# A change to a kernel

A Trainium2 kernel in raw Bass. Each change is traced through the code before it is run; then its result is given, and at the end why.

## The inputs

The reference program's inputs, by name, type and shape:

~~~text
L0_attn_x: float32 [4, 2048, 256]
L0_attn_sin: float32 [1369, 16]
L0_attn_cos: float32 [1369, 16]
L0_attn_w_qkv: float32 [256, 768]
L0_attn_b_qkv: float32 [768]
L0_attn_w_proj: float32 [256, 256]
L0_attn_b_proj: float32 [256]
L0_ffn_w_gate: float32 [704, 256]
L0_ffn_w_up: float32 [704, 256]
L0_ffn_w_down: float32 [256, 704]
~~~

## The kernel

This version passes the check below. Parts that the changes do not touch are left out, as marked.

~~~python
from contextlib import ExitStack
import concourse.bass as bass
from concourse import mybir
F32 = mybir.dt.float32
BF16 = mybir.dt.bfloat16
I32 = mybir.dt.int32
ALU = mybir.AluOpType
ACT = mybir.ActivationFunctionType
AX = mybir.AxisListType
P = 128
B, N, C = 4, 2048, 256
H, DH = 16, 16
HALF = DH // 2
G = B * H
ROPE = 1369
PRE = N - ROPE
FF = 704
FH = FF // 2
BLK = 16
CT = C // P
CHUNK = 512
CHUNKS = N // CHUNK
NCH = B * CHUNKS
KT = N // P
TILES = B * KT
SCALE = 0.25
EPS = 1e-5
PARTS = 3
STACK = 6 * DH
ROWS = STACK + PARTS
UNROLL = 4
FK = [(0, 128), (128, 128), (256, FH - 256)]
BELOW = 1.0 + 2.0 ** -22
# ... lines 34 to 41 stand in the diff
    def __init__(self, eng, i):
        self.eng, self.i, self.products = eng, i, {}
    def __mul__(self, k):
        if k not in self.products:
            self.products[k] = self.eng.snap(self.i * k)
        return self.products[k]
class At:
    def __init__(self, i, c):
        self.i, self.c, self.u = i, c, c % UNROLL
    def times(self, k, plus=0):
        return self.i * (UNROLL * k) + (self.c * k + plus)
    def back(self, steps):
        return At(self.i, self.c - steps)
    def static(self, c):
        return isinstance(self.i, int) and self.c == c
    def quad(self, k, plus=0):
        return self.i * k + (self.c // UNROLL * k + plus)
def wait_after(eng, sem, value):
    if not isinstance(value, int) or value > 0:
        eng.wait_ge(sem, value)
def run_steps(eng, total, stages):
    longest = max(lag for lag, _ in stages)
    first = -(-(longest + UNROLL) // UNROLL) * UNROLL
    last = total // UNROLL * UNROLL
    def straight(s):
        for lag, fn in stages:
            if 0 <= s - lag < total:
                fn(At(0, s - lag))
    if last - first < UNROLL:
        first = last = total + longest
    for s in range(first):
        straight(s)
    if last > first:
        with eng.Fori(0, (last - first) // UNROLL) as register:
            i = Turn(eng, register)
            for u in range(UNROLL):
                for lag, fn in stages:
# ... lines 79 to 91 stand in the diff
    with ctx:
        def sb(name, shape, dt=F32):
            return ctx.enter_context(nc.sbuf_tensor(name, shape, dt))
# ... lines 95 to 101 stand in the diff
        v_all = sb("v_all", [P, B * H * KT * DH])
        wgT = sb("wgT", [P, CT, FF])
        wuT = sb("wuT", [P, CT, FF])
        wdT = sb("wdT", [P, 6, C])
        wp = sb("wp", [P, CT, C])
        bp_bc = sb("bp_bc", [P, C])
# ... lines 108 to 111 left out
        def carve():
            at = [0]
            def take(words, pattern=None, dt=F32, **dims):
                a = arena[:, at[0]:at[0] + words]
                at[0] += words
                assert at[0] <= arena_words
                if dt != F32:
                    a = a.bitcast(dt)
                return a.rearrange(pattern, **dims) if pattern else a
            return take
        take = carve()
# ... lines 123 to 131 left out
        bqk = take(4)
        bv_bc = take(C)
        WB = (6 * C + 6 * C + 2 * FF) // BLK
        take = carve()
        w_nat = take(WB * BLK)
        w_xn = take(WB * BLK)
        w_m = take(WB * BLK)
        w_am, w_sc, w_inv = take(WB), take(WB), take(WB)
        take = carve()
        qs = [take(N // 2, dt=BF16) for _ in range(4)]
        ks = [take(N // 2, dt=BF16) for _ in range(4)]
        pt = [take(N) for _ in range(2)]
        vs = [take(KT * 32, "p (t d) -> p t d", t=KT) for _ in range(2)]
        ost = [take(CHUNK) for _ in range(2)]
        mx = [take(KT * CHUNKS, "p (q c) -> p q c", c=CHUNKS) for _ in range(2)]
# ... lines 147 to 153 stand in the diff
        y_r = [take(C) for _ in range(4)]
        x1_r = [take(C) for _ in range(4)]
        xh_r = [take(C) for _ in range(4)]
        xm_r = [take(C) for _ in range(2)]
        xhT_r = [take(C, "p (c t) -> p c t", c=CT) for _ in range(2)]
        y2_r = [take(C) for _ in range(4)]
# ... lines 160 to 163 left out
        sum1, sum2, var1, var2 = (take(4) for _ in range(4))
        x_am, x_sc, x_inv = ([take(C // BLK) for _ in range(2)] for _ in range(3))
        h_am, h_sc, h_inv = ([take(FF // BLK) for _ in range(2)] for _ in range(3))
        hh_r = [v_all[:, i * FF:(i + 1) * FF] for i in range(4)]
        hm_r = [v_all[:, (4 + i) * FF:(5 + i) * FF] for i in range(2)]
        e_r = [v_all[:, (6 + i) * FF:(7 + i) * FF] for i in range(2)]
# ... lines 170 to 178 stand in the diff
        qk_psum, qk_out, v_psum, v_out = (sem(n) for n in ("qk_psum", "qk_out", "v_psum", "v_out"))
        rot_ready, rotsin, t1_done, qr_done, p1_done, r1_done, p2_done, parts_ready = (sem(n) for n in (
# ... lines 181 to 192 stand in the diff
        y2_done, y2_step, std2_done, ln2_step, o_done = (sem(n) for n in ("y2_done", "y2_step", "std2_done", "ln2_step", "o_done"))
        wg_n = w_nat[:, 0:6 * C].rearrange("p (r c) -> p r c", c=C)
        wu_n = w_nat[:, 6 * C:12 * C].rearrange("p (r c) -> p r c", c=C)
        wd_n = w_nat[:, 12 * C:].rearrange("p (r f) -> p r f", f=FF)
        LEFT = FF - 5 * P
        block = ctx.enter_context(nc.Block())
        @block.sync
        def _(sp):
            for dst, src in ((wg_n, w_gate), (wu_n, w_up)):
                sp.dma_start(dst[:, 0:5, :], src[0:5 * P, :].rearrange("(r p) c -> p r c", p=P)).then_inc(wffn_in, 16)
# ... lines 203 to 216 left out
            def load_x(n):
                wait_after(sp, v_psum, n.times(2, -2))
                sp.dma_start(xt[n.u % 2], xT.rearrange("(c p) t -> p c t", p=P)[:, :, bass.ds(n.times(CHUNK), CHUNK)]
                             ).then_inc(xt_in[n.u % 2], 16)
            def store_parts(n):
                sp.wait_ge(parts_ready, n.times(1, 1))
                for j in range(PARTS):
                    dst = qk_dram[n.quad(1)].rearrange("m j s h d t -> j (s h d) m t")
                    sp.dma_start(dst[j, :, :, n.u * CHUNK:(n.u + 1) * CHUNK], part[n.u % 2][:, j]
                                 ).then_inc(parts_out[n.u % 2], 16)
# ... lines 227 to 260 stand in the diff
            with sp.Fori(1, B) as b:
                with sp.Fori(0, KT // 4) as q:
                    for c in range(4):
                        load_tile(b, q, c)
        @block.tensor
        def _(pe):
# ... lines 267 to 269 left out
            for nat in (wg_n, wu_n):
                for ct in range(CT):
                    for r0, nr in ((0, 4), (4, 2)):
                        wait_after(pe, wt_out, n - 3)
                        for r in range(r0, r0 + nr):
                            rows = min(P, FF - r * P)
                            mm = nc.tensor.transpose(ps[:, n % 4, (r - r0) * P:(r - r0) * P + rows],
# ... lines 277 to 289 left out
            def project(n):
                p = n.u % 2
                pe.wait_ge(xt_in[p], n.quad(32, 16 * (n.u // 2 + 1)))
                for m in range(4):
                    wait_after(pe, qk_out, n.times(4, m - 3))
                    for c in range(CT):
                        mm = nc.tensor.matmul(ps[:, m, :], wqk[:, c, m * P:(m + 1) * P], xt[p][:, c],
                                              start=(c == 0), stop=(c == CT - 1))
                    mm.then_inc(qk_psum, 1)
                for v in range(2):
                    wait_after(pe, v_out, n.times(2, v - 1))
                    for t in range(2):
                        for c in range(CT):
                            mm = nc.tensor.matmul(ps[:, 4 + v, t * C:(t + 1) * C],
                                                  xt[p][:, c, (2 * v + t) * P:(2 * v + t + 1) * P], wv[:, c],
                                                  start=(c == 0), stop=(c == CT - 1))
                    mm.then_inc(v_psum, 1)
            run_steps(pe, NCH, [(0, project)])
            pe.wait_ge(b_const, 2)
# ... lines 309 to 327 stand in the diff
            def t_tile(g, kb, qb):
# ... lines 329 to 375 stand in the diff
            pe.wait_ge(s_done, G * TILES_S)
            def proj(n):
                pe.wait_ge(att_n, n.times(1, 1))
                wait_after(pe, y_done, n.times(1))
                for ct in range(CT):
                    mm = nc.tensor.matmul(ps[:, 0, 0:C], at_r[n.u][:, ct], wp[:, ct], start=(ct == 0), stop=(ct == CT - 1))
                mm.then_inc(proj_psum, 1)
            def xT_tile(n):
                pe.wait_ge(xh_done, n.times(1, 1))
                wait_after(pe, hT_out, n.times(2, -4))
                for ct in range(CT):
                    mm = nc.tensor.transpose(ps[:, 1, ct * P:(ct + 1) * P], xh_r[n.u][:, ct * P:(ct + 1) * P], ident[:, :])
                mm.then_inc(xhT_psum, 1)
            def gate_up(n):
                pe.wait_ge(xhT_out, n.times(1, 1))
                for hf in range(2):
                    wait_after(pe, h_done, n.times(2, hf - 1))
                    for ct in range(CT):
                        for w, bank in ((wgT, 2 + 2 * hf), (wuT, 3 + 2 * hf)):
                            mm = nc.tensor.matmul(ps[:, bank, 0:FH], xhT_r[n.u % 2][:, ct], w[:, ct, hf * FH:(hf + 1) * FH],
# ... lines 396 to 417 left out
        def _(act):
# ... lines 419 to 425 left out
            for hf in range(2):
                for r in range(CT):
# ... lines 428 to 431 left out
                    nc.scalar.activation(wdT[0:nf, 3 * hf + 2, r * P:(r + 1) * P], ps[0:nf, n % 4, 2 * P:3 * P],
                                         ACT.Copy).then_inc(wt_out, 1)
                    n += 1
            act.wait_ge(wa_in, 64)
            act.wait_ge(prep, 4)
            act.wait_ge(wt_out, 12)
            def qk_out_of_psum(n):
                p = n.u % 2
                wait_after(act, t1_done, n.times(1, -1))
# ... lines 441 to 447 stand in the diff
                    nc.scalar.activation(rot[p][a:a + 64], q_f[p][b:b + 64], ACT.Copy).then_inc(rot_ready, 1)
            run_steps(act, NCH, [(0, qk_out_of_psum)])
# ... lines 450 to 495 stand in the diff
                nc.scalar.activation(x1_r[n.u], y_r[n.u], ACT.Identity, bias=shift1[:, n.u:n.u + 1],
                                     scale=rstd1[:, n.u:n.u + 1]).then_inc(x1_done, 1)
            def norm2(n):
                act.wait_ge(ln2_step, n.quad(LN_STEPS, LN_STEPS))
                wait_after(act, out_st[n.u], n.quad(16))
                nc.scalar.activation(o_r[n.u], y2_r[n.u], ACT.Identity, bias=shift2[:, n.u:n.u + 1],
                                     scale=rstd2[:, n.u:n.u + 1]).then_inc(o_done, 1)
# ... lines 503 to 505 left out
            def xT_out(n):
                act.wait_ge(xhT_psum, n.times(1, 1))
                wait_after(act, gu_psum, n.times(2, -2))
                nc.scalar.activation(xhT_r[n.u % 2], ps[:, 1, 0:C].rearrange("p (c t) -> p c t", c=CT),
                                     ACT.Copy).then_inc(xhT_out, 1)
            def hT_out_of_psum(n):
                wait_after(act, dn_psum, n.times(1, -1))
                for hf, bank in enumerate((6, 1)):
                    act.wait_ge(hT_psum, n.times(2, hf + 1))
                    nf = FK[2][1]
                    nc.scalar.activation(hT_r[n.u % 2][:, 3 * hf:3 * hf + 2], ps[:, bank, 0:2 * P]
# ... lines 517 to 560 stand in the diff
            nc.vector.tensor_tensor(w_nat.rearrange("p (b e) -> p b e", e=BLK), w_xn.rearrange("p (b e) -> p b e", e=BLK),
                                    w_sc.unsqueeze(2).broadcast_to([P, WB, BLK]), ALU.mult).then_inc(w_quant, 1)
            nc.vector.memset(cos_t[:, 0:PRE], 1.0).then_inc(prep, 1)
            nc.vector.memset(sin_t[:, 0:PRE], 0.0).then_inc(prep, 1)
# ... lines 565 to 571 stand in the diff
            def times_cos(n):
                p = n.u % 2
                dve.wait_ge(qk_out, n.times(4, 4))
                wait_after(dve, parts_ready, n.times(1, -1))
                nc.vector.tensor_tensor(rop[p], q_f[p], cos_t[:, n.u * CHUNK:(n.u + 1) * CHUNK].unsqueeze(1)
                                        .broadcast_to([P, 4, CHUNK]), ALU.mult).then_inc(t1_done, 1)
# ... lines 578 to 591 left out
            def v_out_of_psum(n):
                for v in range(2):
# ... lines 594 to 596 left out
                    dst = v_all[:, bass.ds(base, H * KT * DH)].rearrange("p (h t d) -> p t h d", h=H, t=KT)
                    nc.vector.tensor_tensor(dst[:, k0:k0 + 2], ps[:, 4 + v, :].rearrange("p (t h d) -> p t h d", t=2, h=H),
                                            bv_bc.rearrange("p (h d) -> p h d", h=H).unsqueeze(1)
                                            .broadcast_to([P, 2, H, DH]), ALU.add).then_inc(v_out, 1)
            run_steps(dve, NCH, [(2, other_parts), (0, times_cos), (0, v_out_of_psum), (1, rope_and_first_part)])
            def maxima(g):
# ... lines 603 to 622 stand in the diff
                if n.u != 3:
                    return
                at = lambda k: n.quad(VAR_STEPS, k)
                dve.wait_ge(in_bn, n.times(1, 1))
                nc.vector.tensor_tensor(ln_d, bn[:, :, 1], bn[:, :, 4], ALU.subtract).then_inc(step, 1)
                nc.vector.tensor_tensor(var, bn[:, :, 2], bn[:, :, 5], ALU.add).then_inc(step, 1)
                nc.vector.tensor_tensor(sums, bn[:, :, 1], bn[:, :, 4], ALU.add).then_inc(step, 1)
                dve.wait_ge(step, at(3))
                nc.vector.tensor_tensor(ln_d, ln_d, ln_d, ALU.mult).then_inc(step, 1)
# ... lines 632 to 635 left out
            def inverse_std(n, sums, var, sd, r, shift, done, step, used):
                if n.u != 3:
                    return
                at = lambda k: n.quad(LN_STEPS, k)
                def link(k, ins):
                    ins.then_inc(step, 1)
                    dve.wait_ge(step, at(k))
                dve.wait_ge(done, n.quad(1, 1))
                wait_after(dve, used, n.times(1, -3))
                link(1, nc.vector.reciprocal(sd, sd))
                link(2, nc.vector.tensor_tensor(ln_t, sd, sd, ALU.mult))
                link(3, nc.vector.tensor_tensor(ln_t, ln_t, var, ALU.mult))
                link(4, nc.vector.tensor_scalar(ln_t, ln_t, -0.5, 1.5, ALU.mult, ALU.add))
# ... lines 649 to 657 stand in the diff
                wait_after(dve, x1_done, n.times(1, -3))
                nc.vector.tensor_tensor(y_r[n.u], ps[:, 0, 0:C], xr_r[n.u], ALU.add).then_inc(y_done, 1)
                dve.wait_ge(y_done, n.times(1, 1))
                nc.vector.bn_stats(bn1[:, n.u], y_r[n.u]).then_inc(y_step, 1)
                variance(n, bn1, sum1, var1, y_step, var1_step)
            def residual2(n):
                dve.wait_ge(dn_psum, n.times(1, 1))
                wait_after(dve, o_done, n.times(1, -3))
                nc.vector.tensor_tensor(y2_r[n.u], ps[:, 7, 0:C], x1_r[n.u], ALU.add).then_inc(y2_done, 1)
# ... lines 667 to 703 stand in the diff
            nc.gpsimd.memset(wu_n[LEFT:P, 5, :], 0.0).then_inc(w_pad, 1)
            pool.wait_ge(prep, 4)
            def times_sin(n):
                p = n.u % 2
                pool.wait_ge(rot_ready, n.times(2, 2))
                nc.gpsimd.tensor_tensor(rot[p], rot[p], sin_t[:, n.u * CHUNK:(n.u + 1) * CHUNK].unsqueeze(1)
                                        .broadcast_to([P, 4, CHUNK]), ALU.mult).then_inc(rotsin, 1)
# ... lines 711 to 718 left out
            for s in range(4):
                mm = nc.gpsimd.memset(ks[s][96:99, :], 1.0)
# ... lines 721 to 723 left out
            for p in range(2):
                nc.gpsimd.memset(vs[p][:, :, DH + 1:], 0.0)
                mm = nc.gpsimd.memset(vs[p][:, :, DH:DH + 1], 1.0)
# ... lines 727 to 732 left out
            def split_maxima(g):
                for r in range(CHUNKS):
                    at = lambda k: g.times(3 * CHUNKS, 3 * r + k)
                    p, q = g.u % 2, slice(4 * r, 4 * r + 4)
                    pool.wait_ge(neg_max, g.times(CHUNKS, r + 1))
                    nc.gpsimd.tensor_tensor(mp[p][:, q, 0], nm[p][:, q], ones[:, :], ALU.mult).then_inc(m_step, 1)
                    pool.wait_ge(m_step, at(1))
                    nc.gpsimd.tensor_tensor(res[p][:, q], nm[p][:, q], mp[p][:, q, 0], ALU.subtract).then_inc(m_step, 1)
                    pool.wait_ge(m_step, at(2))
                    nc.gpsimd.tensor_tensor(mp[p][:, q, 1], res[p][:, q], ones[:, :], ALU.mult).then_inc(m_step, 1)
                    pool.wait_ge(m_step, at(3))
# ... lines 744 to 760 stand in the diff
                v = t.rearrange("p (b e) -> p b e", e=BLK)
                nc.gpsimd.tensor_tensor(t, t, m, ALU.subtract).then_inc(step, 1)
                pool.wait_ge(step, at)
                nc.gpsimd.tensor_tensor(v, v, sc.unsqueeze(2).broadcast_to([P, blocks, BLK]), ALU.mult).then_inc(done, 1)
            def round_x(n):
                pool.wait_ge(xq_step, n.times(8, 8))
                rounded(xh_r[n.u], xm_r[n.u % 2], x_sc[n.u % 2], xr_step, n.times(1, 1), xh_done, C // BLK)
            def round_h(n):
# ... lines 769 to 775 stand in the diff
def kernel(**inputs):
    import numpy as np
    import concourse.bacc as bacc
    from concourse.bass_utils import run_bass_kernel_spmd
    a = {k.removeprefix("L0_"): np.asarray(v) for k, v in inputs.items()}
# ... lines 781 to 787 stand in the diff
        "sinT": a["attn_sin"].T,
        "cosT": a["attn_cos"].T,
        "w_qk": halves_first(w[:, 0:2 * C]),
        "w_v": w[:, 2 * C:],
        "b_qk": halves_first(b[None, 0:2 * C]).reshape(4, P).T,
        "b_v": b[2 * C:],
# ... lines 794 to 808 left out
~~~

## The check

Each version is built for the chip and then run in the instruction-level simulator with its race detector on. The run must end, and the outputs must be finite and agree with the reference within bounds. A version can fail by a data race, a semaphore race, a deadlock, NaN or inf, wrong values, a read of memory that it has not written, or a refusal by the build. The simulator fills memory that was never written with NaN and refuses most reads of bytes that still belong to an earlier tile.

## Change 1, to the kernel above

~~~diff
--- before.py
+++ after.py
@@ -34,8 +34,15 @@
 ROUND = 1.5 * 2.0 ** 22
 EXPONENT = 0x7F800000
 TILES_S = KT * CHUNKS
-S_BANKS, T_BANKS = 3, 3
-M_AFTER = (5, 9, 13)
+S_BANKS, T_BANKS, O_BANK = 4, 3, 7
+AHEAD = 4
+RING = []
+for _i in range(TILES_S):
+    RING.append(("s", _i, 0))
+    if _i == AHEAD - 1:
+        RING.append(("m", CHUNKS - 1, -1))
+    elif _i % 16 == AHEAD - 1:
+        RING.append(("m", _i // 16 - 1, 0))
 VAR_STEPS = 6
 LN_STEPS = 6
 class Turn:
@@ -79,13 +86,25 @@
                     fn(At(i, first + u - lag))
         for s in range(last, total + longest):
             straight(s)
-def bank_of(i, banks):
-    return i % banks if i < TILES_S - 1 else 1
-def before_in_bank(i, banks):
+def ring_place(kind, i):
+    return next(q for q, (k, j, _) in enumerate(RING) if (k, j) == (kind, i))
+def t_bank(i):
+    return S_BANKS + (i % T_BANKS if i < TILES_S - 1 else 1)
+def before_in_bank(i):
     d = 1
-    while bank_of((i - d) % TILES_S, banks) != bank_of(i, banks):
+    while t_bank((i - d) % TILES_S) != t_bank(i):
         d += 1
     return d
+def each_head(eng, first, fn):
+    turns = (G - first) // UNROLL
+    for g in range(first):
+        fn(At(0, g))
+    with eng.Fori(0, turns) as register:
+        i = Turn(eng, register)
+        for j in range(UNROLL):
+            fn(At(i, first + j))
+    for g in range(first + turns * UNROLL, G):
+        fn(At(0, g))
 def layer_kernel(nc, x, xT, sinT, cosT, w_qk, w_v, b_qk, b_v, w_proj, b_proj, w_gate, w_up, w_down, eye, out):
     nc.disable_value_cache = True
     ctx = ExitStack()
@@ -95,7 +114,9 @@
         def sem(name):
             return ctx.enter_context(nc.semaphore(name))
         qk_dram = nc.dram_tensor("qk_parts", (B, 4, PARTS, 2, 8, HALF, N), BF16, kind="Internal").ap()
+        qk_heads = qk_dram.rearrange("b (m k) j s h d t -> (b m) k j s h d t", k=2)
         att_dram = nc.dram_tensor("att", (G, DH + 1, N), F32, kind="Internal").ap()
+        inv_dram = nc.dram_tensor("inverse_sums", (G, N), F32, kind="Internal").ap()
         ps = ctx.enter_context(nc.psum_tensor("ps", [P, 8, 512], F32))
         ident = sb("ident", [P, P])
         ident16 = sb("ident16", [P, P], BF16)
@@ -147,7 +168,7 @@
         nm = [take(KT) for _ in range(2)]
         res = [take(KT) for _ in range(2)]
         mp = [take(KT * 2, "p (q j) -> p q j", dt=BF16, q=KT) for _ in range(2)]
-        take = carve()
+        sum_t = [take(KT) for _ in range(4)]
         at_r = [take(CT * P, "p (c t) -> p c t", c=CT) for _ in range(4)]
         sm_r = [take(CT * P, "p (c t) -> p c t", c=CT) for _ in range(4)]
         xr_r = [take(C) for _ in range(4)]
@@ -170,9 +191,11 @@
         ident_in, wffn_in, wa_in, tab_in, wp_in = (sem(n) for n in ("ident_in", "wffn_in", "wa_in", "tab_in", "wp_in"))
         xt_in = [sem(f"xt_in{i}") for i in range(2)]
         slot_in = [sem(f"slot_in{i}") for i in range(4)]
+        sum_in = [sem(f"sum_in{i}") for i in range(4)]
         c_in = [sem(f"c_in{i}") for i in range(4)]
         parts_out = [sem(f"parts_out{i}") for i in range(2)]
         o_store = [sem(f"o_store{i}") for i in range(2)]
+        inv_out = [sem(f"inv_out{i}") for i in range(4)]
         out_st = [sem(f"out_st{i}") for i in range(4)]
         w_pad, filled, w_step, w_quant, prep = (sem(n) for n in ("w_pad", "filled", "w_step", "w_quant", "prep"))
         wt_psum, wt_out, b_const = sem("wt_psum"), sem("wt_out"), sem("b_const")
@@ -181,12 +204,12 @@
             "rot_ready", "rotsin", "t1_done", "qr_done", "p1_done", "r1_done", "p2_done", "parts_ready"))
         s_psum, s_done, neg_max, m_step, m_split = (sem(n) for n in ("s_psum", "s_done", "neg_max", "m_step", "m_split"))
         mt_psum, mt_out, t_psum, p_ready = (sem(n) for n in ("mt_psum", "mt_out", "t_psum", "p_ready"))
-        pv_step, v_staged, o_out = (sem(n) for n in ("pv_step", "v_staged", "o_out"))
-        recip, att_n, xb_done, proj_psum, y_done, y_step = (sem(n) for n in (
-            "recip", "att_n", "xb_done", "proj_psum", "y_done", "y_step"))
+        pv_step, v_staged, o_out, inverted = (sem(n) for n in ("pv_step", "v_staged", "o_out", "inverted"))
+        att_n, xb_done, proj_psum, y_done, y_step = (sem(n) for n in (
+            "att_n", "xb_done", "proj_psum", "y_done", "y_step"))
         std1_done, ln1_step, x1_done = sem("std1_done"), sem("ln1_step"), sem("x1_done")
         xq_step, xr_step, xh_done, xhT_psum, xhT_out = (sem(n) for n in ("xq_step", "xr_step", "xh_done", "xhT_psum", "xhT_out"))
-        gu_psum, e_done, e1_done, si_step, h_done = (sem(n) for n in ("gu_psum", "e_done", "e1_done", "si_step", "h_done"))
+        gu_psum, e_done, h_done = (sem(n) for n in ("gu_psum", "e_done", "h_done"))
         hq_step, hr_step, hq_done, hT_psum, hT_out, dn_psum = (sem(n) for n in (
             "hq_step", "hr_step", "hq_done", "hT_psum", "hT_out", "dn_psum"))
         var1_step, var2_step = sem("var1_step"), sem("var2_step")
@@ -227,34 +250,64 @@
             run_steps(sp, NCH, [(0, load_x), (3, store_parts)])
             for p in range(2):
                 sp.wait_ge(parts_out[p], 16 * PARTS * NCH // 2)
-            def load_stacks(b, m, wait_from=0):
-                for h8 in range(8):
-                    slot = h8 % 4
-                    if h8 >= wait_from:
-                        sp.wait_ge(t_psum, b * (H * TILES_S) + (8 * m + h8 - 3) * TILES_S)
-                    for i, j in enumerate((0, 0, 0, 1, 1, 2)):
-                        sp.dma_start(qs[slot][DH * i:DH * i + DH, :], qk_dram[b, m, j, :, h8]).then_inc(slot_in[slot], 16)
-                    for i, n in ((0, 3), (3, 2), (5, 1)):
-                        sp.dma_start(ks[slot][DH * i:DH * i + DH * n, :], qk_dram[b, 2 + m, 0:n, :, h8]
-                                     ).then_inc(slot_in[slot], 16)
-            load_stacks(0, 0, wait_from=4)
-            load_stacks(0, 1)
-            with sp.Fori(1, B) as b:
-                load_stacks(b, 0)
-                load_stacks(b, 1)
-            for p in range(2):
-                sp.wait_ge(o_store[p], 16 * CHUNKS * (G // 2 + 1))
+            def load_stack(bm, h8):
+                slot = h8 % 4
+                for i, j in enumerate((0, 0, 0, 1, 1, 2)):
+                    sp.dma_start(qs[slot][DH * i:DH * i + DH, :], qk_heads[bm, 0, j, :, h8]).then_inc(slot_in[slot], 16)
+                for i, n in ((0, 3), (3, 2), (5, 1)):
+                    sp.dma_start(ks[slot][DH * i:DH * i + DH * n, :], qk_heads[bm, 1, 0:n, :, h8]
+                                 ).then_inc(slot_in[slot], 16)
+            def head(bm, c):
+                g = bm * 8 + c if isinstance(bm, int) else G // 2
+                g1, g2, g3, bm4, left = (k if isinstance(bm, int) else sp.snap(k) for k in (
+                    bm * 8 + (c - 1), bm * 8 + (c - 2), bm * 8 + (c - 3), bm + (c + 4) // 8,
+                    bm * 32 + 16 * ((c - 6) // 4 + 1)))
+                if 1 <= g <= G:
+                    sp.wait_ge(o_out, bm * 8 + c)
+                    for qb in range(CHUNKS):
+                        sp.dma_start(att_dram[g1, :, qb * CHUNK:(qb + 1) * CHUNK],
+                                     ost[(c - 1) % 2][32 * qb:32 * qb + DH + 1, :]).then_inc(o_store[(c - 1) % 2], 16)
+                if 2 <= g <= G + 1:
+                    sp.wait_ge(o_store[c % 2], bm * (64 * CHUNKS) + 16 * CHUNKS * ((c - 2) // 2 + 2))
+                    if g >= 6:
+                        sp.wait_ge(inv_out[(c - 2) % 4], left)
+                    sp.dma_start(sum_t[(c - 2) % 4], att_dram[g2, DH, :].rearrange("(p t) -> p t", p=P)
+                                 ).then_inc(sum_in[(c - 2) % 4], 16)
+                if g >= 3:
+                    sp.wait_ge(inverted, bm * 8 + (c - 2))
+                    sp.dma_start(inv_dram[g3].rearrange("(p t) -> p t", p=P), sum_t[(c - 3) % 4]
+                                 ).then_inc(inv_out[(c - 3) % 4], 16)
+                if g < G - 4:
+                    sp.wait_ge(t_psum, bm * (8 * TILES_S) + (c + 1) * TILES_S)
+                    load_stack(bm4, (c + 4) % 8)
+            for h8 in range(4):
+                load_stack(0, h8)
+            for c in range(8):
+                head(0, c)
+            with sp.Fori(1, G // 8 - 1) as bm:
+                for c in range(8):
+                    head(bm, c)
+            for c in range(8):
+                head(G // 8 - 1, c)
             att_v = att_dram.rearrange("(b g) r t -> b g r t", b=B)
+            inv_v = inv_dram.rearrange("(b g) t -> b g t", b=B)
             def load_tile(b, q, c):
                 if not isinstance(q, int):
                     sp.wait_ge(y_done, b * KT + q * 4 + (c - 3))
                 for ct in range(CT):
-                    src = att_v[b, ct * 8:ct * 8 + 8, :, bass.ds(q * (4 * P) + c * P, P)]
-                    sp.dma_start(at_r[c][:, ct], src[:, 0:DH]).then_inc(c_in[c], 16)
-                    sp.dma_start(sm_r[c][:, ct], src[:, DH:DH + 1].broadcast_to([8, DH, P])).then_inc(c_in[c], 16)
+                    heads, tokens = slice(ct * 8, ct * 8 + 8), bass.ds(q * (4 * P) + c * P, P)
+                    sp.dma_start(at_r[c][:, ct], att_v[b, heads, 0:DH, tokens]).then_inc(c_in[c], 16)
+                    sp.dma_start(sm_r[c][:, ct], inv_v[b, heads, tokens].unsqueeze(1).broadcast_to([8, DH, P])
+                                 ).then_inc(c_in[c], 16)
                 sp.dma_start(xr_r[c], x[bass.ds(b * N + q * (4 * P) + c * P, P), :]).then_inc(c_in[c], 16)
             for c in range(4):
                 load_tile(0, 0, c)
+            for c in range(3):
+                head(G // 8, c)
+            for p in range(2):
+                sp.wait_ge(o_store[p], 16 * CHUNKS * (G // 2 + 1))
+            for p in range(4):
+                sp.wait_ge(inv_out[p], 16 * G // 4)
             with sp.Fori(1, KT // 4) as q:
                 for c in range(4):
                     load_tile(0, q, c)
@@ -309,19 +362,32 @@
             pe.wait_ge(prep, 5)
             pe.wait_ge(qk_out, 4 * NCH)
             pe.wait_ge(v_out, 2 * NCH)
+            def ring_free(g, q):
+                back = q - S_BANKS
+                if g.static(0) and back >= 0 and RING[back][2] < 0:
+                    back -= S_BANKS
+                if g.static(0) and back < 0:
+                    return
+                kind, i, head_off = RING[back]
+                h = g.back((1 if back < 0 else 0) - head_off)
+                if kind == "s":
+                    pe.wait_ge(s_done, h.times(TILES_S, i + 1))
+                else:
+                    pe.wait_ge(mt_out, h.times(CHUNKS, i + 1))
             def s_tile(g, i):
                 if i == 0:
                     pe.wait_ge(slot_in[g.u], g.quad(144, 144))
-                wait_after(pe, s_done, g.times(TILES_S, i - before_in_bank(i, S_BANKS) + 1))
+                q = ring_place("s", i)
+                ring_free(g, q)
                 qt, kc = i // CHUNKS, i % CHUNKS
-                nc.tensor.matmul(ps[:, bank_of(i, S_BANKS), :], qs[g.u][0:STACK, qt * P:(qt + 1) * P],
+                nc.tensor.matmul(ps[:, q % S_BANKS, :], qs[g.u][0:STACK, qt * P:(qt + 1) * P],
                                  ks[g.u][0:STACK, kc * CHUNK:(kc + 1) * CHUNK],
                                  start=True, stop=True).then_inc(s_psum, 1)
             def m_tile(g, r):
                 pe.wait_ge(m_split, g.times(CHUNKS, r + 1))
-                wait_after(pe, mt_out, g.times(CHUNKS, r))
-                wait_after(pe, o_out, g.times(1, -1))
-                bank = ps[96:99, 6 + g.u % 2, :].bitcast(BF16)
+                q = ring_place("m", r)
+                ring_free(g.back(RING[q][2]), q)
+                bank = ps[96:99, q % S_BANKS, :].bitcast(BF16)
                 for t in range(4):
                     mm = nc.tensor.transpose(bank[:, t * P:(t + 1) * P], mp[g.u % 2][:, 4 * r + t, 0:PARTS], ident16[:, :])
                 mm.then_inc(mt_psum, 1)
@@ -329,47 +395,45 @@
                 i = kb * CHUNKS + qb
                 if kb == 0:
                     pe.wait_ge(mt_out, g.times(CHUNKS, qb + 1))
-                wait_after(pe, p_ready, g.times(TILES_S, i - before_in_bank(i, T_BANKS) + 1))
-                nc.tensor.matmul(ps[:, S_BANKS + bank_of(i, T_BANKS), :], ks[g.u][0:ROWS, kb * P:(kb + 1) * P],
+                wait_after(pe, p_ready, g.times(TILES_S, i - before_in_bank(i) + 1))
+                nc.tensor.matmul(ps[:, t_bank(i), :], ks[g.u][0:ROWS, kb * P:(kb + 1) * P],
                                  qs[g.u][0:ROWS, qb * CHUNK:(qb + 1) * CHUNK],
                                  start=True, stop=True).then_inc(t_psum, 1)
             def pv(g, kb):
                 if kb == 0:
                     pe.wait_ge(v_staged, g.times(1, 1))
+                    wait_after(pe, o_out, g.times(1))
                 pe.wait_ge(p_ready, g.times(TILES_S, CHUNKS * (kb + 1)))
                 for qb in range(CHUNKS):
-                    mm = nc.tensor.matmul(ps[32 * qb:32 * qb + 32, 6 + g.u % 2, :], vs[g.u % 2][:, kb, :],
+                    mm = nc.tensor.matmul(ps[32 * qb:32 * qb + 32, O_BANK, :], vs[g.u % 2][:, kb, :],
                                           pt[kb % 2][:, qb * CHUNK:(qb + 1) * CHUNK],
                                           start=(kb == 0), stop=(kb == KT - 1))
                 mm.then_inc(pv_step, 1)
             def head(g):
-                nxt, made, last = g.back(-1), 0, g.static(G - 1)
+                nxt, after = g.back(-1), g.back(-2)
                 for kb in range(KT):
-                    due = 0 if last else min(TILES_S, (kb + 1) * TILES_S // (KT - 1))
                     for qb in range(CHUNKS):
                         t_tile(g, kb, qb)
-                        for _ in range((due - made) // (CHUNKS - qb)):
-                            s_tile(nxt, made)
-                            made += 1
-                    if kb in M_AFTER and not last:
-                        m_tile(nxt, M_AFTER.index(kb))
+                        i = kb * CHUNKS + qb + AHEAD
+                        if i < TILES_S and not g.static(G - 1):
+                            s_tile(nxt, i)
+                        elif i >= TILES_S and not g.static(G - 1) and not g.static(G - 2):
+                            s_tile(after, i - TILES_S)
+                    if kb % 4 == 3 and not g.static(G - 1):
+                        m_tile(nxt, kb // 4)
                     if kb:
                         pv(g, kb - 1)
                     elif not g.static(0):
                         pv(g.back(1), KT - 1)
-                if not last:
-                    m_tile(nxt, CHUNKS - 1)
-            for i in range(TILES_S):
-                s_tile(At(0, 0), i)
-            for r in range(CHUNKS):
-                m_tile(At(0, 0), r)
-            head(At(0, 0))
-            with pe.Fori(0, G // 4 - 1) as register:
-                i = Turn(pe, register)
-                for j in range(4):
-                    head(At(i, 1 + j))
-            for g in range(G - 3, G):
-                head(At(0, g))
+            for kind, i, head_off in RING:
+                if kind == "s":
+                    s_tile(At(0, 0), i)
+                elif not head_off:
+                    m_tile(At(0, 0), i)
+            for i in range(AHEAD):
+                s_tile(At(0, 1), i)
+            m_tile(At(0, 0), CHUNKS - 1)
+            each_head(pe, 1, head)
             pv(At(0, G - 1), KT - 1)
             pe.wait_ge(wp_in, 32)
             pe.wait_ge(o_out, G)
@@ -441,7 +505,7 @@
                 for m in range(4):
                     act.wait_ge(qk_psum, n.times(4, m + 1))
                     nc.scalar.activation(q_f[p][:, m], ps[:, m, :], ACT.Identity, bias=bqk[:, m:m + 1],
-                                         scale=SCALE if m < 2 else 1.0).then_inc(qk_out, 1)
+                                         scale=1.0 if m % 2 else SCALE).then_inc(qk_out, 1)
                 act.wait_ge(qk_out, n.times(4, 4))
                 wait_after(act, qr_done, n.times(1, -1))
                 for a, b in ((0, 64), (64, 0)):
@@ -450,46 +514,30 @@
             act.sem_inc(o_store[0], 16 * CHUNKS)
             act.sem_inc(o_store[1], 16 * CHUNKS)
             def maxima(g, r):
+                bank = ring_place("m", r) % S_BANKS
                 act.wait_ge(mt_psum, g.times(CHUNKS, r + 1))
                 nc.scalar.activation(qs[g.u][96:99, r * CHUNK:(r + 1) * CHUNK],
-                                     ps[96:99, 6 + g.u % 2, :].bitcast(BF16)[:, 0:CHUNK], ACT.Copy).then_inc(mt_out, 1)
+                                     ps[96:99, bank, :].bitcast(BF16)[:, 0:CHUNK], ACT.Copy).then_inc(mt_out, 1)
             def out_of_psum(g):
                 act.wait_ge(pv_step, g.times(KT, KT))
                 act.wait_ge(o_store[g.u % 2], g.quad(32 * CHUNKS, 16 * CHUNKS * (g.u // 2 + 1)))
-                nc.scalar.activation(ost[g.u % 2], ps[:, 6 + g.u % 2, :], ACT.Copy).then_inc(o_out, 1)
-            def store(g):
-                act.wait_ge(o_out, g.times(1, 1))
-                for qb in range(CHUNKS):
-                    act.dma_start(att_dram[g.times(1), :, qb * CHUNK:(qb + 1) * CHUNK],
-                                  ost[g.u % 2][32 * qb:32 * qb + DH + 1, :]).then_inc(o_store[g.u % 2], 16)
+                nc.scalar.activation(ost[g.u % 2], ps[:, O_BANK, :], ACT.Copy).then_inc(o_out, 1)
             def head(g):
-                nxt, last = g.back(-1), g.static(G - 1)
                 for kb in range(KT):
                     wait_after(act, pv_step, g.times(KT, kb - 1))
                     for qb in range(CHUNKS):
                         i = kb * CHUNKS + qb
                         act.wait_ge(t_psum, g.times(TILES_S, i + 1))
                         nc.scalar.activation(pt[kb % 2][:, qb * CHUNK:(qb + 1) * CHUNK],
-                                             ps[:, S_BANKS + bank_of(i, T_BANKS), :], ACT.Exp).then_inc(p_ready, 1)
+                                             ps[:, t_bank(i), :], ACT.Exp).then_inc(p_ready, 1)
                         if not g.static(0) and kb == 1 and qb == 0:
                             out_of_psum(g.back(1))
-                    if not g.static(0) and kb == 1:
-                        store(g.back(1))
-                    if kb in M_AFTER and not last:
-                        maxima(nxt, M_AFTER.index(kb))
-                if not last:
-                    maxima(nxt, CHUNKS - 1)
+                    if kb % 4 == 3 and not g.static(G - 1):
+                        maxima(g.back(-1), kb // 4)
             for r in range(CHUNKS):
                 maxima(At(0, 0), r)
-            head(At(0, 0))
-            with act.Fori(0, G // 4 - 1) as register:
-                i = Turn(act, register)
-                for j in range(4):
-                    head(At(i, 1 + j))
-            for g in range(G - 3, G):
-                head(At(0, g))
+            each_head(act, 1, head)
             out_of_psum(At(0, G - 1))
-            store(At(0, G - 1))
             def norm1(n):
                 act.wait_ge(ln1_step, n.quad(LN_STEPS, LN_STEPS))
                 wait_after(act, y2_done, n.times(1, -3))
@@ -517,44 +565,53 @@
                                          .rearrange("p (k t) -> p k t", k=2), ACT.Copy)
                     nc.scalar.activation(hT_r[n.u % 2][0:nf, 3 * hf + 2], ps[0:nf, bank, 2 * P:3 * P],
                                          ACT.Copy).then_inc(hT_out, 1)
-            def one_plus_exp(n):
+            def silu(n):
+                wait_after(act, h_done, n.times(2, -2))
                 for hf in range(2):
-                    e = e_r[n.u % 2][:, hf * FH:(hf + 1) * FH]
                     act.wait_ge(gu_psum, n.times(2, hf + 1))
-                    nc.scalar.activation(e, ps[:, 2 + 2 * hf, 0:FH], ACT.Exp, scale=-1.0).then_inc(e_done, 1)
-                    act.wait_ge(e_done, n.times(2, hf + 1))
-                    nc.scalar.activation(e, e, ACT.Identity, bias=1.0).then_inc(e1_done, 1)
+                    nc.scalar.activation(e_r[n.u % 2][:, hf * FH:(hf + 1) * FH], ps[:, 2 + 2 * hf, 0:FH], ACT.Silu
+                                         ).then_inc(e_done, 1)
             def std(n, step, var, sd, done):
                 if n.u == 3:
                     act.wait_ge(step, n.quad(VAR_STEPS, VAR_STEPS))
                     nc.scalar.activation(sd, var, ACT.Sqrt).then_inc(done, 1)
             run_steps(act, TILES, [
-                (14, norm2), (6, norm1), (7, xT_out), (9, hT_out_of_psum), (7, one_plus_exp),
+                (14, norm2), (6, norm1), (7, xT_out), (9, hT_out_of_psum), (7, silu),
                 (2, lambda n: std(n, var1_step, var1, std1, std1_done)),
                 (10, lambda n: std(n, var2_step, var2, std2, std2_done)), (14, store_out)])
             for c in range(4):
                 act.wait_ge(out_st[c], 16 * TILES // 4)
         @block.vector
         def _(dve):
-            def quantise(x, xn, m, am, sc, inv, step, at, blocks):
-                def link(k, ins):
-                    ins.then_inc(step, 1)
-                    dve.wait_ge(step, at(k))
+            def quantise(jobs):
                 def v(a):
                     return a.rearrange("p (b e) -> p b e", e=BLK)
-                def bc(a):
+                def bc(a, blocks):
                     return a.unsqueeze(2).broadcast_to([P, blocks, BLK])
-                link(1, nc.vector.tensor_reduce(am, v(x), AX.X, ALU.max, apply_absolute_value=True))
-                nc.vector.tensor_scalar(sc, am, 1.0 / 6.0, 1e-12, ALU.mult, ALU.max).then_inc(step, 1)
-                link(3, nc.vector.tensor_scalar(inv, am, BELOW / 6.0, 1e-12 * BELOW, ALU.mult, ALU.max))
-                link(4, nc.vector.reciprocal(inv, inv))
-                link(5, nc.vector.tensor_tensor(v(xn), v(x), bc(inv), ALU.mult))
-                link(6, nc.vector.tensor_scalar(m.bitcast(I32), xn.bitcast(I32), EXPONENT, None, ALU.bitwise_and))
-                link(7, nc.vector.tensor_scalar(m, m, 1.0, ROUND, ALU.max, ALU.mult))
-                return nc.vector.tensor_tensor(xn, xn, m, ALU.add)
+                for k in range(1, 9):
+                    for x, xn, m, am, sc, inv, step, at, blocks in jobs:
+                        if k > 1:
+                            dve.wait_ge(step, at({3: 1, 4: 2}.get(k, k - 1)))
+                        if k == 1:
+                            ins = nc.vector.tensor_reduce(am, v(x), AX.X, ALU.max, apply_absolute_value=True)
+                        elif k == 2:
+                            ins = nc.vector.tensor_scalar(inv, am, BELOW / 6.0, 1e-12 * BELOW, ALU.mult, ALU.max)
+                        elif k == 3:
+                            ins = nc.vector.tensor_scalar(sc, am, 1.0 / 6.0, 1e-12, ALU.mult, ALU.max)
+                        elif k == 4:
+                            ins = nc.vector.reciprocal(inv, inv)
+                        elif k == 5:
+                            ins = nc.vector.tensor_tensor(v(xn), v(x), bc(inv, blocks), ALU.mult)
+                        elif k == 6:
+                            ins = nc.vector.tensor_scalar(m.bitcast(I32), xn.bitcast(I32), EXPONENT, None, ALU.bitwise_and)
+                        elif k == 7:
+                            ins = nc.vector.tensor_scalar(m, m, 1.0, ROUND, ALU.max, ALU.mult)
+                        else:
+                            ins = nc.vector.tensor_tensor(xn, xn, m, ALU.add)
+                        ins.then_inc(step, 1)
             dve.wait_ge(w_pad, 1)
             dve.wait_ge(wffn_in, 80)
-            quantise(w_nat, w_xn, w_m, w_am, w_sc, w_inv, w_step, lambda k: k, WB).then_inc(w_step, 1)
+            quantise([(w_nat, w_xn, w_m, w_am, w_sc, w_inv, w_step, lambda k: k, WB)])
             dve.wait_ge(w_step, 8)
             nc.vector.tensor_tensor(w_xn, w_xn, w_m, ALU.subtract).then_inc(w_quant, 1)
             dve.wait_ge(w_quant, 1)
@@ -565,7 +622,7 @@
             dve.wait_ge(tab_in, 64)
             nc.vector.tensor_scalar(sin_t[0:64, PRE:N], sin_t[0:64, PRE:N], -1.0, None, ALU.mult).then_inc(prep, 1)
             dve.wait_ge(wa_in, 64)
-            nc.vector.tensor_scalar(bqk[:, 0:2], bqk[:, 0:2], SCALE, None, ALU.mult).then_inc(prep, 1)
+            nc.vector.tensor_scalar(bqk[:, 0:4:2], bqk[:, 0:4:2], SCALE, None, ALU.mult).then_inc(prep, 1)
             dve.wait_ge(ident_in, 16)
             nc.vector.tensor_copy(ident16[:, :], ident[:, :]).then_inc(prep, 1)
             dve.wait_ge(prep, 5)
@@ -603,20 +660,21 @@
                 for i in range(TILES_S):
                     qt, kc = i // CHUNKS, i % CHUNKS
                     dve.wait_ge(s_psum, g.times(TILES_S, i + 1))
-                    nc.vector.tensor_reduce(mx[g.u % 2][:, qt, kc:kc + 1], ps[:, bank_of(i, S_BANKS), :], AX.X,
+                    nc.vector.tensor_reduce(mx[g.u % 2][:, qt, kc:kc + 1], ps[:, ring_place("s", i) % S_BANKS, :], AX.X,
                                             ALU.max).then_inc(s_done, 1)
                     if i % 16 == 15:
                         dve.wait_ge(s_done, g.times(TILES_S, i + 1))
                         r = i // 16
                         nc.vector.tensor_reduce(nm[g.u % 2][:, 4 * r:4 * r + 4], mx[g.u % 2][:, 4 * r:4 * r + 4], AX.X,
                                                 ALU.max, negate=True).then_inc(neg_max, 1)
-            maxima(At(0, 0))
-            with dve.Fori(0, G // 4 - 1) as register:
-                i = Turn(dve, register)
-                for j in range(4):
-                    maxima(At(i, 1 + j))
+                    if i == 47 and not (isinstance(g.i, int) and g.c < 3):
+                        invert_sums(g.back(3))
+            def invert_sums(g):
+                dve.wait_ge(sum_in[g.u], g.quad(16, 16))
+                nc.vector.reciprocal(sum_t[g.u], sum_t[g.u]).then_inc(inverted, 1)
+            each_head(dve, 3, maxima)
             for g in range(G - 3, G):
-                maxima(At(0, g))
+                invert_sums(At(0, g))
             dve.wait_ge(pv_step, G * KT)
             dve.wait_ge(o_out, G)
             def variance(n, bn, sums, var, in_bn, step):
@@ -649,9 +707,6 @@
                 link(5, nc.vector.tensor_tensor(r, sd, ln_t, ALU.mult))
                 nc.vector.scalar_tensor_tensor(out=shift, in0=sums, scalar=-0.5, in1=r,
                                                op0=ALU.mult, op1=ALU.mult).then_inc(step, 1)
-            def sum_inverse(n):
-                dve.wait_ge(c_in[n.u], n.quad(80, 80))
-                nc.vector.reciprocal(sm_r[n.u], sm_r[n.u]).then_inc(recip, 1)
             def residual1(n):
                 dve.wait_ge(proj_psum, n.times(1, 1))
                 dve.wait_ge(xb_done, n.times(1, 1))
@@ -667,37 +722,33 @@
                 dve.wait_ge(y2_done, n.times(1, 1))
                 nc.vector.bn_stats(bn2[:, n.u], y2_r[n.u]).then_inc(y2_step, 1)
                 variance(n, bn2, sum2, var2, y2_step, var2_step)
-            def quantise_x(n):
+            def job_x(n):
                 p = n.u % 2
                 dve.wait_ge(x1_done, n.times(1, 1))
                 wait_after(dve, xhT_psum, n.times(1, -3))
                 wait_after(dve, xh_done, n.times(1, -1))
-                quantise(x1_r[n.u], xh_r[n.u], xm_r[p], x_am[p], x_sc[p], x_inv[p], xq_step,
-                         lambda k: n.times(8, k), C // BLK).then_inc(xq_step, 1)
-            def quantise_h(n):
+                return (x1_r[n.u], xh_r[n.u], xm_r[p], x_am[p], x_sc[p], x_inv[p], xq_step, lambda k: n.times(8, k), C // BLK)
+            def job_h(n):
                 p = n.u % 2
-                nb = FH // BLK
                 wait_after(dve, hq_done, n.times(2, -2))
-                for hf in range(2):
-                    cols, blks = slice(hf * FH, (hf + 1) * FH), slice(hf * nb, (hf + 1) * nb)
-                    dve.wait_ge(h_done, n.times(2, hf + 1))
-                    quantise(hh_r[n.u][:, cols], hh_r[n.u][:, cols], hm_r[p][:, cols], h_am[p][:, blks], h_sc[p][:, blks],
-                             h_inv[p][:, blks], hq_step, lambda k: n.times(16, 8 * hf + k), nb).then_inc(hq_step, 1)
+                dve.wait_ge(h_done, n.times(2, 2))
+                return (hh_r[n.u], hh_r[n.u], hm_r[p], h_am[p], h_sc[p], h_inv[p], hq_step, lambda k: n.times(8, k), FF // BLK)
+            def quantise_xh(n):
+                quantise([job_x(n)] + ([job_h(n.back(2))] if n.c >= 2 else []))
+            def quantise_last_h(n):
+                if n.static(TILES - 2) or n.static(TILES - 1):
+                    quantise([job_h(n)])
             def silu_up(n):
                 wait_after(dve, hT_psum, n.times(2, -6))
                 for hf in range(2):
                     cols = slice(hf * FH, (hf + 1) * FH)
-                    e, h = e_r[n.u % 2][:, cols], hh_r[n.u][:, cols]
-                    dve.wait_ge(e1_done, n.times(2, hf + 1))
-                    nc.vector.reciprocal(e, e).then_inc(si_step, 1)
-                    dve.wait_ge(si_step, n.times(4, 2 * hf + 1))
-                    nc.vector.tensor_tensor(h, ps[:, 2 + 2 * hf, 0:FH], e, ALU.mult).then_inc(si_step, 1)
-                    dve.wait_ge(si_step, n.times(4, 2 * hf + 2))
-                    nc.vector.tensor_tensor(h, ps[:, 3 + 2 * hf, 0:FH], h, ALU.mult).then_inc(h_done, 1)
+                    dve.wait_ge(e_done, n.times(2, hf + 1))
+                    nc.vector.tensor_tensor(hh_r[n.u][:, cols], ps[:, 3 + 2 * hf, 0:FH], e_r[n.u % 2][:, cols],
+                                            ALU.mult).then_inc(h_done, 1)
             run_steps(dve, TILES, [
                 (3, lambda n: inverse_std(n, sum1, var1, std1, rstd1, shift1, std1_done, ln1_step, x1_done)),
                 (11, lambda n: inverse_std(n, sum2, var2, std2, rstd2, shift2, std2_done, ln2_step, o_done)),
-                (10, residual2), (2, residual1), (1, sum_inverse), (6, quantise_x), (8, quantise_h), (7, silu_up)])
+                (10, residual2), (2, residual1), (6, quantise_xh), (8, quantise_last_h), (7, silu_up)])
         @block.gpsimd
         def _(pool):
             nc.gpsimd.memset(wg_n[LEFT:P, 5, :], 0.0)
@@ -744,17 +795,11 @@
                     nc.gpsimd.tensor_tensor(mp[p][:, q, 2], res[p][:, q], mp[p][:, q, 1], ALU.subtract).then_inc(m_split, 1)
                     if r == 0:
                         stage_v(g)
-            split_maxima(At(0, 0))
-            with pool.Fori(0, G // 4 - 1) as register:
-                i = Turn(pool, register)
-                for j in range(4):
-                    split_maxima(At(i, 1 + j))
-            for g in range(G - 3, G):
-                split_maxima(At(0, g))
+            each_head(pool, 1, split_maxima)
             pool.wait_ge(wp_in, 32)
             pool.wait_ge(pv_step, G * KT)
             def normalise(n):
-                pool.wait_ge(recip, n.times(1, 1))
+                pool.wait_ge(c_in[n.u], n.quad(80, 80))
                 nc.gpsimd.tensor_tensor(at_r[n.u], at_r[n.u], sm_r[n.u], ALU.mult).then_inc(att_n, 1)
                 nc.gpsimd.tensor_tensor(xr_r[n.u], xr_r[n.u], bp_bc[:, :], ALU.add).then_inc(xb_done, 1)
             def rounded(t, m, sc, step, at, done, blocks):
@@ -769,7 +814,7 @@
                 p, nb = n.u % 2, FH // BLK
                 for hf in range(2):
                     cols = slice(hf * FH, (hf + 1) * FH)
-                    pool.wait_ge(hq_step, n.times(16, 8 * hf + 8))
+                    pool.wait_ge(hq_step, n.times(8, 8))
                     rounded(hh_r[n.u][:, cols], hm_r[p][:, cols], h_sc[p][:, hf * nb:(hf + 1) * nb], hr_step,
                             n.times(2, hf + 1), hq_done, nb)
             run_steps(pool, TILES, [(1, normalise), (6, round_x), (8, round_h)])
@@ -781,7 +826,7 @@
     x, w, b = a["attn_x"], a["attn_w_qkv"], a["attn_b_qkv"]
     def halves_first(t):
         rows = t.shape[0]
-        return t.reshape(rows, 4, 8, 2, HALF).transpose(0, 1, 3, 2, 4).reshape(rows, 2 * C)
+        return t.reshape(rows, 2, 2, 8, 2, HALF).transpose(0, 2, 1, 4, 3, 5).reshape(rows, 2 * C)
     arrays = {
         "x": x.reshape(B * N, C),
         "xT": x.reshape(B * N, C).T,
~~~

### Trace

**Step 1. Hunks in order.**
- Constants: `S_BANKS` 4, `T_BANKS` 3, `O_BANK` 7, `AHEAD` 4, and a `RING` list of s and m entries.
- Helpers: `ring_place`, `t_bank`, `before_in_bank`, `each_head`.
- DRAM: `qk_heads` view, `inv_dram`.
- Arena: `sum_t` (4 x 16 words) replaces a `carve()`, so the layer buffers follow the attention buffers.
- Semaphores: `sum_in`, `inv_out`, `inverted` added; `recip`, `e1_done`, `si_step` dropped.
- SP: `load_stack`, `head`, reciprocal sums through `sum_t`, early `load_tile`.
- PE: `ring_free`, `s_tile`, `m_tile`, `pv` into bank 7, new `head` schedule.
- ACT: scale by `m % 2`, maxima from ring banks, stores moved to SP, `silu`.
- DVE: interleaved `quantise`, strided `bqk`, `invert_sums`, joint jobs.
- Pool: `each_head`, `normalise` waits `c_in`, `round_h` waits 8 per tile.
- Host: `halves_first` reordered.

**Step 2. RING by hand.** For i = 3, `("m", 3, -1)` follows s3. For i = 19, 35, 51 the entries are m0, m1, m2 with offset 0. Places: s0-s3 at 0-3, m3 at 4, s4-s19 at 5-20, m0 at 21, s20-s35 at 22-37, m1 at 38, s36-s51 at 39-54, m2 at 55, s52-s63 at 56-67. The length is 68, a multiple of 4, so banks continue cleanly from head to head. T banks are 4-6 and O is 7; no overlap with 0-3.

**Step 3. Does PE issue in ring order?** In `head(g)`, `i = kb * CHUNKS + qb + AHEAD`. At kb 3 the last s tile is 19, then `m_tile(nxt, 0)`. At kb 7 it is 35 then m1; at kb 11 it is 51 then m2. At kb 15, i is 64..67, giving s0-s3 of `after`, then `m_tile(nxt, 3)`. This matches the ring: m3 of head g+1 sits at place 4 of head g+2.

**Step 4. First trip of `ring_free`.** Head 0: places 0-3 return. Place 8 (s7) has back 4, an entry with offset -1, so back becomes 0 and it waits on s0. Place 25 waits `mt_out` 1, which ACT supplies in its opening `maxima(At(0, 0), r)` loop. For m3 of head 0, PE has issued s0-s3 of head 1; `ring_free(At(0,1), 4)` gives back 0 and waits `s_done` 64 + 1 = 65. DVE reaches it in `maxima(1)`. The prologue runs.

**Step 5. A middle trip.** Take PE head 10: after s0-s3 of head 12, `m_tile(11, 3)` waits `s_done` 12*64 + 1. Head 12's s0 has been issued, and DVE reads it after finishing head 11. Then s7 of head 12 (place 8) waits `mt_out` for `g.back(1)`, 11*4 + 4, met by ACT's `maxima(g.back(-1), 3)` at the end of its head 10. Bank 0 is ordered by completed reads, as the Trainium skill's PSUM page requires (guard by bank). No conflict is found here.

**Step 6. Does the SP chain stall the middle?** DVE `maxima(g)` at i 47 needs `sum_in` of head g-3, loaded in SP `head(g-1)`. That load follows `o_out` g-1, which ACT gives at kb 1 of head g-1, and `o_store` for g-3. `t_psum`, the end of PE head g-1, is waited on only after that load. `inverted` there needs g-3, from `maxima(g-1)`, already run. Counts agree: `left` for g = 6 is 16, for g = 14 it is 48, matching (g-6)//4 + 1 earlier stores on the slot. `o_store` at g = 2 is 128, the initial 64 plus four DMAs of 16.

**Step 7. `pv` with one output bank.** `pv(g, 0)` waits `o_out` >= g. PE issues it after t tiles 4-7 of head g; tile 7 needs `p_ready` for tile 4. ACT performs Exp for tile 4, then `out_of_psum(g-1)`, whose `pv_step` comes from kb 0. That order closes without a cycle.

**Step 8. The last trips.** `each_head(pe, 1, head)` has (64-1)//4 = 15 turns: heads 1-60 in the loop, then 61, 62, 63. In head 61, `after` is 63 and its s0-s3 are issued. In head 62, the branch `elif i >= TILES_S and not g.static(G - 1) and not g.static(G - 2)` skips s tiles, since head 64 does not exist. The next test is only `if kb % 4 == 3 and not g.static(G - 1): m_tile(nxt, kb // 4)`. Is the matching wait skipped too?

**Step 9. Follow that call.** At kb 15 of head 62 it is `m_tile(At(0, 63), 3)`. `q = ring_place("m", 3)` is 4 and `RING[4][2]` is -1, so `ring_free(g.back(RING[q][2]), q)` receives At(0, 64). Neither `static(0)` branch applies. back = 4 - 4 = 0, `RING[0]` is `("s", 0, 0)`, and h = At(0, 64).back(0). The wait is `pe.wait_ge(s_done, h.times(TILES_S, i + 1))` = 64*64 + 1 = 4097.

**Step 10. Can `s_done` reach 4097?** Its increment is in DVE `maxima`, one for each of 64 tiles. `each_head(dve, 3, maxima)` covers heads 0-2, 3-62 (15 turns) and 63: 64 heads, 4096 increments. A later line even uses `pe.wait_ge(s_done, G * TILES_S)`, that is 4096, as the final total. No printed line adds another. PE stops before the last maxima transposes.

**Step 11. Who is held?** PE issues neither m3 of head 63 nor `pv(62, 14)`, which comes after it. ACT's `maxima(63, 3)` waits `mt_out`'s source `mt_psum` for ever. `o_out` stalls, so SP and later stages stall. The cycle cannot be broken by any schedule.

**Step 12. Remaining places.** The q/k order agrees: host `halves_first`, `bqk[:, 0:4:2]`, scale by `m % 2`, and `qk_heads` all place q at even m. Arena: the stacked buffers total about 26K words; `arena_words` is in lines left out, so the assert cannot be formed, though the projection phase appears to need a similar size. `quantise` keeps eight increments per job, and `round_h` waits 8 accordingly. `silu` and the fused jobs run only after the PE point above, so they cannot be met first.

**Step 13. Weighing.** The forecast is a hang: PE at the end of head 62 waits for 4097 on a semaphore whose total is 4096. It is certain on every schedule and follows from printed lines. The unseen arena size is a lesser possibility for an earlier refusal; no earlier race was found.

Verdict before the run: it deadlocks (chance of passing: 3 in 100).

### Result

The version deadlocked.

~~~text
DeadlockException: Deadlock detected!
simulate(): machine quiescent with 33 timeline(s) still parked — deadlock:
  core 0 I-11870: parked on SemWait { wait: SyncWait { sync_type: semaphore, id: 156, ant_name: Some("mt_psum"), wait_mode: sem_ge_imm, wait_value: Some(256), wait_reg: None }, receive_overhead_ns: 8 }
  core 0 I-15515: parked on SemWait { wait: SyncWait { sync_type: semaphore, id: 112, ant_name: Some("sum_in1"), wait_mode: sem_ge_imm, wait_value: Some(256), wait_reg: None }, receive_overhead_ns: 7 }
  core 0 I-17955: parked on SemWait { wait: SyncWait { sync_type: semaphore, id: 160, ant_name: Some("pv_step"), wait_mode: sem_ge_imm, wait_value: Some(1024), wait_reg: None }, receive_overhead_ns: 8 }
  core 0 I-1832: parked on SemWait { wait: SyncWait { sync_type: semaphore, id: 162, ant_name: Some("o_out"), wait_mode: sem_ge_imm, wait_value: Some(63), wait_reg: None }, receive_overhead_ns: 0 }
  core 0 I-7935: parked on SemWait { wait: SyncWait { sync_type: semaphore, id: 152, ant_name: Some("s_done"), wait_mode: sem_ge_imm, wait_value: Some(4097), wait_reg: None }, receive_overhead_ns: 29 }
[cut]
~~~

## Trying a fix

Step 9 found it: the parked `s_done` 4097 is PE's wait in `ring_free(At(0, 64), 4)`, and step 10 gives the total 4096. ACT's `mt_psum` 256 hangs behind it. The repair waits for bank 0's real previous user, s60 of head 63: 4093. The message is cut.

~~~diff
--- before.py
+++ after.py
@@ -365,5 +365,5 @@
             def ring_free(g, q):
                 back = q - S_BANKS
-                if g.static(0) and back >= 0 and RING[back][2] < 0:
+                if g.static(G) or g.static(0) and back >= 0 and RING[back][2] < 0:
                     back -= S_BANKS
                 if g.static(0) and back < 0:
~~~

Only m3 of head 63 reaches `At(0, 64)`. Back becomes -4, place 64 of head 63, so the wait is 63 * 64 + 61 = 4093, and it guards the same bank 0. Heads 62 and 63 can then drain, and the final `o_store` 2112 and `inv_out` 256 totals agree. The layer phase has not run yet: the joint `quantise` jobs, `silu` values or partly left-out waits may hide a second fault. Chance of passing: 80 in 100.

The patched version passed the check.

The run confirms the repair and settles the forecast's doubt: the joint `quantise` jobs and `silu` ran and passed; the patched version was not run on a chip. It cures the fault. 4093 counts the reduction of s60, the last tile of head 63 in bank 0, so the bank stays guarded. Only the call with head 64 takes the new branch; no overlap and no part of the change is given up.

## Why change 1 failed

The rule that decides comes from the code: a wait value above the total of a semaphore's increments is never met, whatever the schedule. The earlier `m_tile` wrote banks 6 and 7 and waited on `mt_out` and `o_out`, not on `s_done`, so no transpose depended on a tile of a later head. A chip would hang as well (not run): the Trainium skill's page on debugging hangs lists unsatisfiable semaphore waits.

The trace in hindsight. The forecast was right. Steps 8 to 10 decided it and hold, and step 11's chain matches the parked waits. Step 11's word "cycle" is wrong: the waits form a chain that ends at PE's wait for an increment that no instruction makes, and none of the held engines could supply it.

Step 12's "about 26K words" rests partly on left-out lines: the printed buffers sum to 14656 words for attention and 8568 for the layer phase, together 23224, so the rest is a guess. The result settles that doubt, since the program was built and reached head 62 without an earlier reported race. The layer phase did not run in the failing version; it ran and passed in the patched version.

To carry over. When a ring lets one entry wait on the next head's work, evaluate that wait for the final head, where the next head does not exist, and compare its value with the semaphore's total increments.
